# Frequency-domain attention, LayerNorm modulation and a group-routed gated expert feed-forward block

A Trainium2 kernel in raw Bass, and a series of changes to it. Each change is traced through the code, then its result is given.

The kernel normalises and modulates the input, attends over selected frequencies through table matmuls, then routes tokens by a sort and a radix threshold into a gated feed-forward block. TensorE, VectorE, ScalarE, GpSimd and the sync engine each run their own stream, ordered only by counting semaphores. The last phase runs over `NCH` = 8 chunks of 512 tokens with `KT` = 16 hidden tiles each: up and gate matmuls go to banks 0 to 3, the down projection gathers in `bank[4]`, and `shift_out` scales it into `outt`. `turn_back` transposes `outt` into `bank[5]`, `results` adds the residual into `res`, and the sync engine stores `res`. The semaphores `outt_ready`, `back_mm`, `res_ready` and `stored` carry this chain, and an initial increment on each of the last three stands for a chunk before chunk 0.

## The inputs

The reference program's inputs, by name, type and shape:

~~~text
L0_attn_query: float32 [4, 1024, 128]
L0_attn_Wq: float32 [128, 128]
L0_attn_bq: float32 [128]
L0_attn_Wk: float32 [128, 128]
L0_attn_bk: float32 [128]
L0_attn_Wv: float32 [128, 128]
L0_attn_bv: float32 [128]
L0_attn_Wo: float32 [128, 128]
L0_attn_bo: float32 [128]
L0_ffn_Wr: float32 [128, 64]
L0_ffn_br: float32 [64]
L0_ffn_Wup: float32 [64, 128, 32]
L0_ffn_bup: float32 [64, 32]
L0_ffn_Wgate: float32 [64, 128, 32]
L0_ffn_bgate: float32 [64, 32]
L0_ffn_Wdown: float32 [64, 32, 128]
L0_ffn_bdown: float32 [64, 128]
L0_c: float32 [4, 128]
L0_wmod: float32 [128, 768]
~~~

## The kernel

This version passes the check below.

~~~python
from contextlib import ExitStack
import numpy as np
import concourse.bass as bass
from concourse import mybir
ALU = mybir.AluOpType
ACT = mybir.ActivationFunctionType
F32 = mybir.dt.float32
I32 = mybir.dt.int32
AX = mybir.AxisListType
P = 128
B, L, D = 4, 1024, 128
HEADS, DH = 16, 8
KTOP = 64
A = L // P
AH = A // 2
HALF = L // 2
NF = L // 2 + 1
NRE = (HALF // 2 + 1, HALF // 2)
BH = B * HEADS
E, H, G, KSEL = 64, 32, 64, 16
TOK = B * L
TILES = TOK // P
KT = E * H // P
CH = 512
NCH = TOK // CH
TPC = CH // P
HT = TOK // 2
NG = HT // G
GROUPS = TOK // G * KSEL
EPS = 1e-5
RATIO = 16
SHIFTS = (27, 23, 19, 15, 11, 7, 3, 0)
NEVER = 1e30
C_ID, C_ONE, C_SGN, C_SEL, C_EXP = 0, P, 2 * P, 2 * P + 1, 2 * P + 1 + B * BH
C_ALL = C_EXP + B * P
V_C, V_UP, V_GATE, V_ALL = 0, B, B + KT, B + 2 * KT
W_Q, W_K, W_V, W_O, W_L, W_ALL = 0, P, 2 * P, 3 * P, 4 * P, 4 * P + 1
def transform_tables():
    t = np.arange(HALF)[:, None]
    fwd, inv = [], []
    for par in range(2):
        fre = 2 * np.arange(NRE[par])[None, :] + par
        fim = fre[:, 1:HALF // 2] if par == 0 else fre
        are, aim = 2 * np.pi * ((t * fre) % L) / L, 2 * np.pi * ((t * fim) % L) / L
        fwd.append(np.concatenate([np.cos(are), -np.sin(aim)], axis=1))
        weight = np.where((fre == 0) | (fre == HALF), 1.0, 2.0)
        inv.append(np.concatenate([weight * np.cos(are), -2.0 * np.sin(aim)], axis=1).T / L)
    fwd = np.stack(fwd, axis=1).reshape(AH, P, 2, HALF).transpose(1, 0, 2, 3)
    inv = np.concatenate(inv, axis=0).reshape(A, P, HALF).transpose(1, 0, 2)
    return (np.ascontiguousarray(fwd.reshape(P, -1), dtype=np.float32),
            np.ascontiguousarray(inv.reshape(P, -1), dtype=np.float32))
def constants():
    c = np.zeros((P, C_ALL), np.float32)
    c[:, C_ID:C_ID + P] = np.eye(P)
    c[:, C_ONE:C_ONE + P] = 1.0
    c[:, C_SGN] = np.where(np.arange(P) < E, 1.0, -1.0)
    for b in range(B):
        for ch in range(D):
            row = b * HEADS + ch // DH
            c[ch, C_SEL + b * BH + row] = 1.0
            c[row, C_EXP + b * P + ch] = 1.0
    return c
def round_bits():
    bits = np.zeros((len(SHIFTS), RATIO), np.int32)
    for r, s in enumerate(SHIFTS):
        width = (SHIFTS[r - 1] if r else 31) - s
        bits[r] = np.minimum(np.arange(RATIO), 2 ** width - 1).astype(np.int32) << s
    return np.ascontiguousarray(np.broadcast_to(bits.reshape(1, -1), (P, bits.size)))
def build(nc, x, cst, bits, cols, rows, wmod, wqkv, wo, tabf, tabi, wr, br, wup, wgate, wdown, bdown, out):
    with ExitStack() as ctx:
        def sb(name, shape, dt=F32):
            return ctx.enter_context(nc.sbuf_tensor(name, shape, dt))
        def sem(name):
            return ctx.enter_context(nc.semaphore(name))
        bank = [ctx.enter_context(nc.psum_tensor(f"bank{i}", [P, 512], F32)) for i in range(8)]
        x_sb = sb("x_sb", [P, B, A, D])
        xn = sb("xn", [P, A, B, D])
        region_fold = sb("region_fold", [P, 2, AH, B * D])
        fold = region_fold
        h2t = region_fold[:, :, :, :].rearrange("p s a n -> p (s a n)")
        region_table = sb("region_table", [P, 2, HT])
        tabf_sb = region_table[:, :, :].rearrange("p s (a c) -> p (s a c)", a=2).rearrange(
            "p (a s c) -> p a s c", a=AH, s=2)
        keys = region_table
        tabi_sb = sb("tabi_sb", [P, A, HALF])
        region_freq = sb("region_freq", [P, B, 2, HALF])
        xf = region_freq
        flat_freq = region_freq[:, :, :, :].rearrange("p b s n -> p (b s n)")
        prob = flat_freq[:, 0:HT].rearrange("p (j h e) -> p j h e", h=2, e=E)
        probt = flat_freq[:, HT:2 * HT]
        region_q = sb("region_q", [P, B, 2, HALF])
        qf = region_q
        gated = region_q[:, :, :, :].rearrange("p b s n -> p (b s n)")
        of = sb("of", [P, B, 2, HALF])
        vf = sb("vf", [P, B, NF])
        yf = sb("yf", [P, A, B * D])
        cst_sb = sb("cst_sb", [P, C_ALL])
        bits_sb = sb("bits_sb", [P, len(SHIFTS) * RATIO], I32)
        cols_sb = sb("cols_sb", [P, V_ALL])
        rows_sb = sb("rows_sb", [1, W_ALL])
        wmod_sb = sb("wmod_sb", [P, 6 * D])
        wqkv_sb = sb("wqkv_sb", [P, 3, D])
        wo_sb = sb("wo_sb", [P, D])
        wr_sb = sb("wr_sb", [P, E])
        br_sb = sb("br_sb", [P, E])
        wup_sb = sb("wup_sb", [P, KT, P])
        wgate_sb = sb("wgate_sb", [P, KT, P])
        wdown_sb = sb("wdown_sb", [P, KT, D])
        bdown_sb = sb("bdown_sb", [E, D])
        sc = sb("sc", [P, B])
        scb = sb("scb", [P, B, P])
        mods = sb("mods", [P, 6, B])
        camod = sb("camod", [P, 2, B])
        sal = sb("sal", [P, B])
        gsign = sb("gsign", [P, B * D])
        gabs = sb("gabs", [P, B * D])
        gval = sb("gval", [P, B * D])
        gb8 = sb("gb8", [P, B, 2])
        wob = sb("wob", [P, B, D])
        bol = sb("bol", [1, B * D])
        stats = sb("stats", [P, B, A, 6])
        lns = sb("lns", [P, 7, B, 2])
        acc = sb("acc", [P, 2, B, 2])
        qmean = sb("qmean", [P, 2, B])
        top8 = sb("top8", [BH, 8])
        hstat = sb("hstat", [BH, 4])
        sm = sb("sm", [P, 3, 8])
        gsum = sb("gsum", [P, NG])
        gmin = sb("gmin", [P, NG])
        cand = sb("cand", [P, RATIO])
        cnt = sb("cnt", [P, RATIO])
        hit = sb("hit", [P, RATIO])
        tau = sb("tau", [P, 1])
        gpen = sb("gpen", [P, NG])
        vth = sb("vth", [P, 3])
        rden = sb("rden", [P, TILES])
        def carve(region, shape):
            free = list(shape[1:])
            at, size = region[1], int(np.prod(free))
            region[1] += size
            assert region[1] <= region[0].shape[1]
            view = region[0][0:shape[0], at:at + size]
            if len(free) == 2:
                return view.rearrange("p (a b) -> p a b", b=free[1])
            if len(free) == 3:
                return view.rearrange("p (a b c) -> p a b c", b=free[1], c=free[2])
            return view
        before_y = [yf[:, :, :].rearrange("p a n -> p (a n)"), 0]
        sq = carve(before_y, [P, 2, HALF])
        e2 = carve(before_y, [P, 2, NRE[0]])
        mag = carve(before_y, [P, 2, NRE[0]])
        prodqk = carve(before_y, [P, 2, NRE[0]])
        after_y = [yf[:, :, :].rearrange("p a n -> p (a n)"), 0]
        swapped = carve(after_y, [P, HT])
        cmp = carve(after_y, [P, RATIO, NG])
        after_fold = [h2t, 0]
        energy = carve(after_fold, [BH, NF])
        nsel = carve(after_fold, [BH, NF])
        masked = carve(after_fold, [BH, NF])
        attn = carve(after_fold, [BH, NF])
        av = carve(after_fold, [P, NRE[0]])
        after_q = [region_q[:, :, :, :].rearrange("p b s n -> p (b s n)"), 0]
        tsum = carve(after_q, [P, 2, B * D])
        after_of = [of[:, :, :, :].rearrange("p b s n -> p (b s n)"), 0]
        logit = carve(after_of, [P, 2, 8, E])
        silu = carve(after_of, [P, 2, CH])
        glin = carve(after_of, [P, 2, CH])
        after_tabi = [tabi_sb[:, :, :].rearrange("p a n -> p (a n)"), 0]
        hid = carve(after_tabi, [P, 4, CH])
        outt = carve(after_tabi, [P, CH])
        res = carve(after_tabi, [P, TPC, D])
        ident = cst_sb[:, C_ID:C_ID + P]
        ones = cst_sb[:, C_ONE:C_ONE + P]
        ld_c = sem("ld_c")
        ld_x = [sem(f"ld_x{a}") for a in range(AH)]
        ld_mod = sem("ld_mod")
        ld_tabf = sem("ld_tabf")
        ld_w = sem("ld_w")
        ld_tabi = sem("ld_tabi")
        ld_ffn = sem("ld_ffn")
        sc_done = sem("sc_done")
        scb_done = sem("scb_done")
        mod_mm = sem("mod_mm")
        mod_read = sem("mod_read")
        var_ready = sem("var_ready")
        std_ready = sem("std_ready")
        xn_ready = sem("xn_ready")
        plus_ready = sem("plus_ready")
        minus_ready = sem("minus_ready")
        fwd_ready = sem("fwd_ready")
        xf_act = sem("xf_act")
        xf_dve = sem("xf_dve")
        xf_fixed = sem("xf_fixed")
        q_mm = sem("q_mm")
        k_mm = sem("k_mm")
        v_mm = sem("v_mm")
        q_kept = sem("q_kept")
        sq_ready = sem("sq_ready")
        e2_ready = sem("e2_ready")
        mag_ready = sem("mag_ready")
        prod_ready = sem("prod_ready")
        v_kept = sem("v_kept")
        head_sums = sem("head_sums")
        en_read = sem("en_read")
        smax_ready = sem("smax_ready")
        exp_ready = sem("exp_ready")
        attn_ready = sem("attn_ready")
        nsel_ready = sem("nsel_ready")
        qmean_ready = sem("qmean_ready")
        spread = sem("spread")
        oim_ready = sem("oim_ready")
        ore_ready = sem("ore_ready")
        y_mm = sem("y_mm")
        y_act = sem("y_act")
        y_fixed = sem("y_fixed")
        inv_even = sem("inv_even")
        inv_odd = sem("inv_odd")
        inv_read = sem("inv_read")
        tr_mm = sem("tr_mm")
        h2_act = sem("h2_act")
        h2_dve = sem("h2_dve")
        logit_mm = sem("logit_mm")
        logit_read = sem("logit_read")
        centred = sem("centred")
        rexp = sem("rexp")
        prob_ready = sem("prob_ready")
        prob_tr = sem("prob_tr")
        probt_ready = sem("probt_ready")
        cmp_done = sem("cmp_done")
        cnt_mm = sem("cnt_mm")
        gate_half = sem("gate_half")
        gate_dup = sem("gate_dup")
        den_mm = sem("den_mm")
        up_mm = sem("up_mm")
        gate_mm = sem("gate_mm")
        silu_ready = sem("silu_ready")
        gate_used = sem("gate_used")
        hid_ready = sem("hid_ready")
        down_mm = sem("down_mm")
        outt_ready = sem("outt_ready")
        back_mm = sem("back_mm")
        res_ready = sem("res_ready")
        stored = sem("stored")
        dve_chain = sem("dve_chain")
        block = ctx.enter_context(nc.Block())
        def pair(view, a):
            return view[:, :, a:a + AH + 1:AH]
        @block.sync
        def _(sp):
            xv = x.rearrange("b (a p) d -> a p b d", p=P)
            for a in range(AH):
                for t in (a, a + AH):
                    sp.dma_start(x_sb[:, :, t, :], xv[t]).then_inc(ld_x[a], 16)
            sp.dma_start(wqkv_sb[:, :, :], wqkv.rearrange("d (s n) -> d s n", s=3)).then_inc(ld_w, 16)
            sp.dma_start(wo_sb[:, :], wo).then_inc(ld_w, 16)
            sp.dma_start(tabi_sb[:, :, :], tabi.rearrange("p (a n) -> p a n", a=A)).then_inc(ld_tabi, 16)
            sp.dma_start(wr_sb[:, :], wr).then_inc(ld_ffn, 16)
            sp.dma_start(br_sb[:, :], br.partition_broadcast(P)).then_inc(ld_ffn, 16)
            sp.dma_start(bdown_sb[:, :], bdown).then_inc(ld_ffn, 16)
            sp.dma_start(bits_sb[:, :], bits).then_inc(ld_ffn, 16)
            sp.dma_start(wup_sb[:, :, :], wup.rearrange("d (k n) -> d k n", k=KT)).then_inc(ld_ffn, 16)
            sp.dma_start(wgate_sb[:, :, :], wgate.rearrange("d (k n) -> d k n", k=KT)).then_inc(ld_ffn, 16)
            sp.dma_start(wdown_sb[:, :, :], wdown.rearrange("d (k n) -> d k n", k=KT)).then_inc(ld_ffn, 16)
            sp.wait_ge(gate_half, 2)
            sp.dma_start(gated[E:P, 0:HT], gated[0:E, 0:HT]).then_inc(gate_dup, 16)
            sp.dma_start(gated[0:E, HT:TOK], gated[E:P, HT:TOK]).then_inc(gate_dup, 16)
            ov = out.rearrange("b (c j p) d -> (b c) p j d", j=TPC, p=P)
            sp.sem_inc(stored, 16)
            with sp.Fori(0, NCH) as n:
                sp.wait_ge(res_ready, n * TPC + 2 * TPC)
                sp.dma_start(ov[bass.ds(n, 1)].rearrange("o p j d -> (o p) j d"), res[:, :, :]).then_inc(stored, 16)
            sp.wait_ge(stored, 16 * (NCH + 1))
        @block.gpsimd
        def _(pool):
            for a in range(AH):
                pool.wait_ge(xn_ready, a + 1)
                nc.gpsimd.tensor_tensor(fold[:, 1, a, :].rearrange("p (b d) -> p b d", b=B),
                                        xn[:, a], xn[:, a + AH], ALU.subtract).then_inc(minus_ready, 1)
        @block.scalar
        def _(act):
            act.dma_start(cols_sb[:, :], cols).then_inc(ld_c, 16)
            act.dma_start(rows_sb[:, :], rows).then_inc(ld_c, 16)
            act.dma_start(wmod_sb[:, :], wmod).then_inc(ld_mod, 16)
            act.dma_start(cst_sb[:, :], cst).then_inc(ld_c, 16)
            act.dma_start(tabf_sb, tabf.rearrange("p (a s c) -> p a s c", a=AH, s=2)).then_inc(ld_tabf, 16)
            act.wait_ge(ld_c, 48)
            nc.scalar.activation(sc[:, :], cols_sb[:, V_C:V_C + B], ACT.Silu).then_inc(sc_done, 1)
            def std(n):
                act.wait_ge(var_ready, n + 1)
                nc.scalar.activation(lns[:, 5], lns[:, 4], ACT.Sqrt).then_inc(std_ready, 1)
            for a in range(AH):
                std(a)
            for b in range(B):
                act.wait_ge(fwd_ready, 2 * b + 1)
                act.wait_ge(mod_read, 2)
                nc.scalar.activation(xf[:, b, 0, :], bank[2 * b][:, :], ACT.Copy,
                                     scale=camod[:, 0, b:b + 1]).then_inc(xf_act, 1)
            def magnitude(i):
                act.wait_ge(e2_ready, i + 1)
                if i >= 2:
                    act.wait_ge(head_sums, i - 1)
                par = i % 2
                nc.scalar.activation(mag[:, par, 0:NRE[par]], e2[:, par, 0:NRE[par]],
                                     ACT.Sqrt).then_inc(mag_ready, 1)
            for i in range(2 * B):
                b, par = i // 2, i % 2
                n = NRE[par]
                act.wait_ge(q_mm, i + 1)
                nc.scalar.activation(qf[:, b, par, 0:n], bank[par][:, 0:n], ACT.Copy,
                                     accum_out=acc[:, 0, b, par:par + 1])
                nc.scalar.activation(qf[:, b, par, n:HALF], bank[par][:, n:HALF], ACT.Copy,
                                     accum_out=acc[:, 1, b, par:par + 1]).then_inc(q_kept, 1)
                if i >= 2:
                    act.wait_ge(e2_ready, i - 1)
                nc.scalar.activation(sq[:, par, :], bank[par][:, :], ACT.Square).then_inc(sq_ready, 1)
                if i >= 1:
                    magnitude(i - 1)
            magnitude(2 * B - 1)
            act.wait_ge(smax_ready, 1)
            nc.scalar.activation(attn[:, :], masked[:, :], ACT.Exp, bias=hstat[:, 1:2],
                                 scale=1.0 / (DH ** 0.5 + 1e-8), accum_out=hstat[:, 2:3]).then_inc(exp_ready, 1)
            act.wait_ge(qmean_ready, 1)
            for i in range(2 * B):
                par, b = i // B, i % B
                act.wait_ge(spread, i + 1)
                lo = 1 - par
                nc.scalar.activation(of[:, b, par, NRE[par]:HALF], bank[2 + b % 2][:, lo:HALF // 2],
                                     ACT.Copy, scale=qmean[:, 1, b:b + 1]).then_inc(oim_ready, 1)
            for i in range(A):
                act.wait_ge(y_mm, i + 1)
                nc.scalar.copy(yf[:, i, :], bank[4 + i % 4][:, :]).then_inc(y_act, 1)
            for a in range(AH):
                std(AH + a)
            for n in range(0, NCH, 2):
                b = n // 2
                act.wait_ge(tr_mm, n + 1)
                nc.scalar.activation(h2t[:, CH * n:CH * (n + 1)], bank[4 + n % 4][:, :], ACT.Identity,
                                     scale=camod[:, 1, b:b + 1], bias=mods[:, 3, b:b + 1]).then_inc(h2_act, 1)
            for g in range(B):
                act.wait_ge(centred, g + 1)
                nc.scalar.activation(logit[:, g % 2], logit[:, g % 2], ACT.Exp).then_inc(rexp, 1)
            for g in range(4):
                act.wait_ge(prob_tr, g + 1)
                nc.scalar.copy(probt[:, CH * g:CH * (g + 1)], bank[4 + g][:, :]).then_inc(probt_ready, 1)
            def shift_out(n):
                act.wait_ge(down_mm, (n + 1) * KT)
                act.wait_ge(back_mm, n + 1)
                nc.scalar.activation(outt[:, :], bank[4][:, :], ACT.Copy,
                                     scale=gb8[:, :, :].rearrange("p b c -> p (b c)")[:, bass.ds(n, 1)]
                                     ).then_inc(outt_ready, 1)
            def silus(n, first):
                for k in range(KT):
                    if k == 2 and not first:
                        shift_out(n - 1)
                    act.wait_ge(up_mm, n * KT + (k + 1))
                    if not (first and k < 2):
                        act.wait_ge(gate_used, n * KT + (k - 1))
                    nc.scalar.activation(silu[:, k % 2, :], bank[k % 2][:, :], ACT.Silu,
                                         bias=cols_sb[:, V_UP + k:V_UP + k + 1]).then_inc(silu_ready, 1)
            silus(0, True)
            with act.Fori(1, NCH) as n:
                silus(n, False)
            shift_out(NCH - 1)
        @block.vector
        def _(dve):
            steps = [0]
            def link(ins):
                steps[0] += 1
                ins.then_inc(dve_chain, 1)
                dve.wait_ge(dve_chain, steps[0])
            v = nc.vector
            dve.wait_ge(sc_done, 1)
            v.tensor_copy(scb[:, :, :], sc[:, :].unsqueeze(2).broadcast_to([P, B, P])).then_inc(scb_done, 1)
            def ln_stats(a):
                for b in range(B):
                    for t in (a, a + AH):
                        ins = v.bn_stats(stats[:, b, t, :], x_sb[:, b, t, :])
                link(ins)
                st = pair(stats, a)
                me, m2e, mo, m2o = st[:, :, :, 1], st[:, :, :, 2], st[:, :, :, 4], st[:, :, :, 5]
                v.tensor_tensor(lns[:, 0], me, mo, ALU.add)
                v.tensor_tensor(lns[:, 1], me, mo, ALU.subtract)
                link(v.tensor_tensor(lns[:, 2], m2e, m2o, ALU.add))
                v.tensor_scalar(lns[:, 6], lns[:, 0], 0.5, None, ALU.mult)
                v.scalar_tensor_tensor(out=lns[:, 3], in0=lns[:, 1], scalar=0.25, in1=lns[:, 1],
                                       op0=ALU.mult, op1=ALU.mult)
                link(v.tensor_scalar(lns[:, 2], lns[:, 2], 1.0 / D, EPS, ALU.mult, ALU.add))
                v.tensor_tensor(lns[:, 4], lns[:, 3], lns[:, 2], ALU.add).then_inc(var_ready, 1)
            def ln_apply(n, a):
                dve.wait_ge(std_ready, n + 1)
                link(v.reciprocal(lns[:, 5], lns[:, 5]))
                for b in range(B):
                    for s, t in enumerate((a, a + AH)):
                        ins = v.tensor_scalar(xn[:, t, b, :], x_sb[:, b, t, :], lns[:, 6, b, s:s + 1],
                                              lns[:, 5, b, s:s + 1], ALU.subtract, ALU.mult)
                ins.then_inc(xn_ready, 1)
            def modulation():
                dve.wait_ge(mod_mm, 1)
                link(v.tensor_copy(mods[:, :, :], bank[0][:, 0:6 * B].rearrange("p (m b) -> p m b", b=B)))
                v.tensor_scalar(camod[:, 0, :], mods[:, 1, :], 1.0, None, ALU.add)
                v.tensor_scalar(camod[:, 1, :], mods[:, 4, :], 1.0, None, ALU.add)
                v.tensor_scalar(sal[:, :], mods[:, 0, :], float(L), None, ALU.mult)
                link(v.tensor_copy(gval[:, :], bank[1][:, :]))
                dve.sem_inc(mod_read, 1)
                link(away_from_zero(gb8[:, :, 0], mods[:, 5, :], B))
                v.tensor_copy(gb8[:, :, 1], gb8[:, :, 0])
                away_from_zero(gval[:, :], gval[:, :], B * D).then_inc(mod_read, 1)
            def away_from_zero(out_, g, n):
                link(v.tensor_scalar(gsign[:, 0:n], g, 0.0, None, ALU.is_ge))
                v.tensor_scalar(gsign[:, 0:n], gsign[:, 0:n], 2.0, -1.0, ALU.mult, ALU.add)
                link(v.scalar_tensor_tensor(out=gabs[:, 0:n], in0=g, scalar=-1.0, in1=g, op0=ALU.mult, op1=ALU.max))
                return v.scalar_tensor_tensor(out=out_, in0=gabs[:, 0:n], scalar=0.25, in1=gsign[:, 0:n],
                                              op0=ALU.max, op1=ALU.mult)
            for a in range(AH):
                dve.wait_ge(ld_x[a], 32)
                ln_stats(a)
                if a == 0:
                    modulation()
                ln_apply(a, a)
                dve.wait_ge(xn_ready, a + 1)
                v.tensor_tensor(fold[:, 0, a, :].rearrange("p (b d) -> p b d", b=B),
                                xn[:, a], xn[:, a + AH], ALU.add).then_inc(plus_ready, 1)
            dve.wait_ge(ld_w, 32)
            dve.wait_ge(mod_read, 2)
            v.tensor_tensor(wob[:, :, :], wo_sb[:, :].unsqueeze(1).broadcast_to([P, B, D]),
                            gval[:, :].rearrange("p (b d) -> p b d", b=B), ALU.mult)
            link(v.scalar_tensor_tensor(out=bol[:, :].rearrange("p (b d) -> p b d", b=B),
                                        in0=rows_sb[0:1, W_O:W_O + D].unsqueeze(1).broadcast_to([1, B, D]),
                                        scalar=float(L), in1=gval[0:1, :].rearrange("p (b d) -> p b d", b=B),
                                        op0=ALU.mult, op1=ALU.mult))
            for b in range(B):
                dve.wait_ge(fwd_ready, 2 * b + 2)
                v.tensor_scalar(xf[:, b, 1, :], bank[2 * b + 1][:, :], camod[:, 0, b:b + 1], None,
                                ALU.mult).then_inc(xf_dve, 1)
                dve.wait_ge(xf_act, b + 1)
                v.tensor_tensor(xf[:, b, 0, 0:1], xf[:, b, 0, 0:1], sal[:, b:b + 1],
                                ALU.add).then_inc(xf_fixed, 1)
            for i in range(2 * B):
                b, par = i // 2, i % 2
                n = NRE[par]
                if i >= 2:
                    dve.wait_ge(head_sums, i - 1)
                dve.wait_ge(k_mm, i + 1)
                dve.wait_ge(q_kept, i + 1)
                v.tensor_tensor(prodqk[:, par, 0:n], bank[2][:, 0:n], qf[:, b, par, 0:n],
                                ALU.mult).then_inc(prod_ready, 1)
                dve.wait_ge(v_mm, i + 1)
                v.tensor_copy(vf[:, b, par * NRE[0]:par * NRE[0] + n], bank[3][:, 0:n]).then_inc(v_kept, 1)
                dve.wait_ge(sq_ready, i + 1)
                if i >= 2:
                    dve.wait_ge(mag_ready, i - 1)
                if par == 0:
                    v.tensor_copy(e2[:, 0, 0:HALF // 2 + 1:HALF // 2], sq[:, 0, 0:HALF // 2 + 1:HALF // 2])
                    v.tensor_tensor(e2[:, 0, 1:HALF // 2], sq[:, 0, 1:HALF // 2], sq[:, 0, n:HALF],
                                    ALU.add).then_inc(e2_ready, 1)
                else:
                    v.tensor_tensor(e2[:, 1, 0:n], sq[:, 1, 0:n], sq[:, 1, n:HALF],
                                    ALU.add).then_inc(e2_ready, 1)
            v.tensor_tensor(qmean[:, :, :], acc[:, :, :, 0], acc[:, :, :, 1], ALU.add)
            dve.wait_ge(head_sums, 2 * B)
            link(v.tensor_copy(energy[:, 0:NRE[0]], bank[4][0:BH, 0:NRE[0]]))
            link(v.tensor_copy(energy[:, NRE[0]:NF], bank[5][0:BH, 0:NRE[1]]))
            v.tensor_scalar(qmean[:, :, :], qmean[:, :, :], 1.0 / NF, None, ALU.mult).then_inc(qmean_ready, 1)
            for _i in range(KTOP // 8):
                link(v.max(top8[:, :], energy[:, :]))
                link(v.match_replace(energy[:, :], top8[:, :], energy[:, :], -1.0))
            v.tensor_scalar(nsel[:, :], energy[:, :], 0.0, None, ALU.is_ge).then_inc(nsel_ready, 1)
            dve.wait_ge(nsel_ready, 1)
            for s, (lo, hi) in enumerate(((0, NRE[0]), (NRE[0], NF))):
                ins = v.scalar_tensor_tensor(out=masked[:, lo:hi], in0=nsel[:, lo:hi], scalar=-NEVER,
                                             in1=bank[6 + s][0:BH, 0:hi - lo], op0=ALU.mult, op1=ALU.add)
            ins.then_inc(en_read, 1)
            dve.wait_ge(en_read, 1)
            link(v.tensor_reduce(hstat[:, 0:1], masked[:, :], AX.X, ALU.max))
            v.tensor_scalar(hstat[:, 1:2], hstat[:, 0:1], -1.0 / (DH ** 0.5 + 1e-8), None,
                            ALU.mult).then_inc(smax_ready, 1)
            dve.wait_ge(exp_ready, 1)
            link(v.reciprocal(hstat[:, 3:4], hstat[:, 2:3]))
            v.tensor_scalar(attn[:, :], attn[:, :], hstat[:, 3:4], None, ALU.mult).then_inc(attn_ready, 1)
            for i in range(2 * B):
                par, b = i // B, i % B
                n = NRE[par]
                dve.wait_ge(spread, i + 1)
                link(v.tensor_tensor(av[:, 0:n], bank[b % 2][:, 0:n],
                                     vf[:, b, par * NRE[0]:par * NRE[0] + n], ALU.mult))
                dve.wait_ge(oim_ready, i + 1)
                v.scalar_tensor_tensor(out=of[:, b, par, 0:n], in0=bank[2 + b % 2][:, 0:n],
                                       scalar=qmean[:, 0, b:b + 1], in1=av[:, 0:n],
                                       op0=ALU.mult, op1=ALU.add).then_inc(ore_ready, 1)
                dve.wait_ge(ore_ready, i + 1)
            dve.wait_ge(y_act, 1)
            v.tensor_tensor(yf[0:1, 0, :], yf[0:1, 0, :], bol[:, :], ALU.add).then_inc(y_fixed, 1)
            for a in range(AH):
                dve.wait_ge(inv_even, a + 1)
                ev = bank[a % 2][:, :].rearrange("p (b d) -> p b d", b=B)
                od = bank[2 + a % 2][:, :].rearrange("p (b d) -> p b d", b=B)
                ts = [tsum[:, s, :].rearrange("p (b d) -> p b d", b=B) for s in range(2)]
                v.tensor_tensor(ts[0], x_sb[:, :, a, :], ev, ALU.add)
                link(v.tensor_tensor(ts[1], x_sb[:, :, a + AH, :], ev, ALU.add))
                dve.wait_ge(inv_odd, a + 1)
                v.tensor_tensor(x_sb[:, :, a, :], ts[0], od, ALU.add)
                v.tensor_tensor(x_sb[:, :, a + AH, :], ts[1], od, ALU.subtract).then_inc(inv_read, 1)
                dve.wait_ge(inv_read, a + 1)
                ln_stats(a)
                ln_apply(AH + a, a)
            for n in range(1, NCH, 2):
                dve.wait_ge(tr_mm, n + 1)
                v.tensor_scalar(h2t[:, CH * n:CH * (n + 1)], bank[4 + n % 4][:, :], camod[:, 1, n // 2:n // 2 + 1],
                                mods[:, 3, n // 2:n // 2 + 1], ALU.mult, ALU.add).then_inc(h2_dve, 1)
            def bcast(s):
                return s.unsqueeze(2).broadcast_to([P, 8, E])
            def centre(g):
                lg = logit[:, g % 2]
                dve.wait_ge(logit_mm, g + 1)
                v.tensor_tensor(lg, bank[g][:, :].rearrange("p (j e) -> p j e", e=E),
                                br_sb[:, :].unsqueeze(1).broadcast_to([P, 8, E]), ALU.add).then_inc(logit_read, 1)
                dve.wait_ge(logit_read, g + 1)
                link(v.tensor_reduce(sm[:, 0, :], lg, AX.X, ALU.max))
                v.tensor_tensor(lg, lg, bcast(sm[:, 0, :]), ALU.subtract).then_inc(centred, 1)
            def normalise(g):
                lg = logit[:, g % 2]
                dve.wait_ge(rexp, g + 1)
                link(v.tensor_reduce(sm[:, 1, :], lg, AX.X, ALU.add))
                link(v.reciprocal(sm[:, 2, :], sm[:, 1, :]))
                v.tensor_tensor(prob[:, 8 * (g % 2):8 * (g % 2) + 8, g // 2, :], lg, bcast(sm[:, 2, :]),
                                ALU.mult).then_inc(prob_ready, 1)
            centre(0)
            for g in range(1, B):
                centre(g)
                normalise(g - 1)
                dve.wait_ge(prob_ready, g)
            normalise(B - 1)
            for g in range(4):
                dve.wait_ge(probt_ready, g + 1)
                link(v.tensor_scalar(keys[:, 0, CH * g:CH * (g + 1)], probt[:, CH * g:CH * (g + 1)],
                                     cst_sb[:, C_SGN:C_SGN + 1], None, ALU.mult))
            cur = 0
            def exchange(src, dst, dist, mirrored):
                s = keys[:, src, :].rearrange("p (m two d) -> p m two d", two=2, d=dist)
                o = keys[:, dst, :].rearrange("p (m two d) -> p m two d", two=2, d=dist)
                lo, hi = s[:, :, 0, :], s[:, :, 1, :]
                ohi = o[:, :, 1, :]
                if mirrored:
                    hi, ohi = hi[:, :, ::-1], ohi[:, :, ::-1]
                v.tensor_tensor(o[:, :, 0, :], lo, hi, ALU.max)
                link(v.tensor_tensor(ohi, lo, hi, ALU.min))
            dist = 1
            while dist < HT:
                exchange(cur, 1 - cur, dist, True)
                cur = 1 - cur
                d = dist // 2
                while d >= 1:
                    exchange(cur, 1 - cur, d, False)
                    cur = 1 - cur
                    d //= 2
                dist *= 2
            v.tensor_copy(swapped[0:E, :], keys[E:P, cur, :])
            link(v.tensor_copy(swapped[E:P, :], keys[0:E, cur, :]))
            link(v.scalar_tensor_tensor(out=keys[:, 1 - cur, :], in0=swapped[:, :], scalar=-1.0,
                                        in1=keys[:, cur, :], op0=ALU.mult, op1=ALU.max))
            cur = 1 - cur
            d = HT // 2
            while d >= G:
                exchange(cur, 1 - cur, d, False)
                cur = 1 - cur
                d //= 2
            link(v.tensor_scalar(swapped[:, :], keys[:, cur, :], cst_sb[:, C_SGN:C_SGN + 1], None, ALU.mult))
            gv = swapped[:, :].rearrange("p (q g) -> p q g", g=G)
            v.tensor_reduce(gsum[:, :], gv, AX.X, ALU.add)
            v.tensor_reduce(gmin[:, :], gv, AX.X, ALU.min)
            dve.wait_ge(ld_ffn, 112)
            link(v.memset(tau[:, :], 0.0))
            base = steps[0]
            with dve.Fori(0, len(SHIFTS)) as r:
                ti = tau[:, :].bitcast(I32).broadcast_to([P, RATIO])
                v.tensor_tensor(cand[:, :].bitcast(I32), ti, bits_sb[:, bass.ds(r * RATIO, RATIO)],
                                ALU.bitwise_or).then_inc(dve_chain, 1)
                dve.wait_ge(dve_chain, r * 4 + (base + 1))
                v.tensor_tensor(cmp[:, :, :], gsum[:, :].unsqueeze(1).broadcast_to([P, RATIO, NG]),
                                cand[:, :].unsqueeze(2).broadcast_to([P, RATIO, NG]),
                                ALU.is_ge).then_inc(dve_chain, 1)
                dve.wait_ge(dve_chain, r * 4 + (base + 2))
                v.tensor_reduce(cnt[:, :], cmp[:, :, :], AX.X, ALU.add).then_inc(cmp_done, 1)
                dve.wait_ge(cnt_mm, r + 1)
                v.scalar_tensor_tensor(out=hit[:, :], in0=bank[7][:, 0:RATIO], scalar=float(GROUPS),
                                       in1=cand[:, :], op0=ALU.is_ge, op1=ALU.mult).then_inc(dve_chain, 1)
                dve.wait_ge(dve_chain, r * 4 + (base + 3))
                v.tensor_reduce(tau[:, :], hit[:, :], AX.X, ALU.max).then_inc(dve_chain, 1)
                dve.wait_ge(dve_chain, r * 4 + (base + 4))
            steps[0] = base + 4 * len(SHIFTS)
            link(v.tensor_scalar(gpen[:, :], gsum[:, :], tau[:, 0:1], NEVER, ALU.is_lt, ALU.mult))
            link(v.tensor_tensor(gpen[:, :], gpen[:, :], gmin[:, :], ALU.max))
            link(v.tensor_reduce(vth[:, 0:1], gpen[:, :], AX.X, ALU.min))
            v.tensor_copy(vth[0:E, 1:2], vth[E:P, 0:1])
            link(v.tensor_copy(vth[E:P, 1:2], vth[0:E, 0:1]))
            link(v.tensor_tensor(vth[:, 2:3], vth[:, 0:1], vth[:, 1:2], ALU.min))
            dve.wait_ge(probt_ready, 4)
            for s in range(2):
                rows_ = slice(E * s, E * s + E)
                v.scalar_tensor_tensor(out=gated[rows_, HT * s:HT * s + HT], in0=probt[rows_, :],
                                       scalar=vth[rows_, 2:3], in1=probt[rows_, :],
                                       op0=ALU.is_ge, op1=ALU.mult).then_inc(gate_half, 1)
            dve.wait_ge(den_mm, 1)
            link(v.tensor_scalar(rden[:, :], bank[6][:, 0:TILES], 1e-6, None, ALU.add))
            link(v.reciprocal(rden[:, :], rden[:, :]))
            xt = x_sb[:, :, :, :].rearrange("p b a d -> p (b a) d")
            dve.wait_ge(gate_dup, 32)
            def results(n):
                dve.wait_ge(back_mm, n + 2)
                dve.wait_ge(stored, (n + 1) * 16)
                for j in range(TPC):
                    t = bass.ds(n * TPC + j, 1)
                    v.scalar_tensor_tensor(out=res[:, j, :], in0=bank[5][:, P * j:P * (j + 1)],
                                           scalar=rden[:, t],
                                           in1=xt[:, t, :].rearrange("p o d -> p (o d)"),
                                           op0=ALU.mult, op1=ALU.add).then_inc(res_ready, 1)
            def hidden(n, first):
                for k in range(KT):
                    done = n * KT + k
                    dve.wait_ge(gate_mm, done + 1)
                    dve.wait_ge(silu_ready, done + 1)
                    v.scalar_tensor_tensor(out=glin[:, k % 2, :], in0=bank[2 + k % 2][:, :],
                                           scalar=cols_sb[:, V_GATE + k:V_GATE + k + 1], in1=silu[:, k % 2, :],
                                           op0=ALU.add, op1=ALU.mult).then_inc(gate_used, 1)
                    dve.wait_ge(gate_used, done + 1)
                    if not (first and k < 4):
                        dve.wait_ge(down_mm, done - 3)
                    v.tensor_tensor(hid[:, k % 4, :], glin[:, k % 2, :], gated[:, bass.ds(n * CH, CH)],
                                    ALU.mult).then_inc(hid_ready, 1)
                    if k == KT // 2 and not first:
                        results(n - 1)
            dve.sem_inc(res_ready, TPC)
            hidden(0, True)
            with dve.Fori(1, NCH) as n:
                hidden(n, False)
            results(NCH - 1)
        @block.tensor
        def _(pe):
            mm = nc.tensor.matmul
            pe.wait_ge(ld_mod, 16)
            pe.wait_ge(sc_done, 1)
            for m in range(6):
                mm(bank[0][:, B * m:B * (m + 1)], wmod_sb[:, D * m:D * (m + 1)], sc[:, :], start=True, stop=True)
            pe.wait_ge(scb_done, 1)
            for b in range(B):
                last = mm(bank[1][:, D * b:D * (b + 1)], scb[:, b, :], wmod_sb[:, 2 * D:3 * D],
                          start=True, stop=True)
            last.then_inc(mod_mm, 1)
            pe.wait_ge(ld_tabf, 16)
            pe.wait_ge(mod_read, 1)
            for a in range(AH):
                pe.wait_ge(plus_ready, a + 1)
                pe.wait_ge(minus_ready, a + 1)
                for b in range(B):
                    for par in range(2):
                        last = mm(bank[2 * b + par][:, :], fold[:, par, a, D * b:D * (b + 1)],
                                  tabf_sb[:, a, par, :], start=(a == 0), stop=(a == AH - 1))
                        if a == AH - 1:
                            last.then_inc(fwd_ready, 1)
            def project(i):
                b, par = i // 2, i % 2
                n = NRE[par]
                pe.wait_ge(xf_fixed, b + 1)
                pe.wait_ge(xf_dve, b + 1)
                for s, (done, bk, width, w) in enumerate(((q_mm, bank[par], HALF, W_Q), (k_mm, bank[2], n, W_K),
                                                          (v_mm, bank[3], n, W_V))):
                    if i == 0 and s == 1:
                        pe.wait_ge(xf_act, 2)
                    if i == 0 and s == 2:
                        pe.wait_ge(xf_dve, 2)
                    if s == 0 and i >= 2:
                        pe.wait_ge(sq_ready, i - 1)
                    if s == 1 and i >= 1:
                        pe.wait_ge(prod_ready, i)
                    if s == 2 and i >= 1:
                        pe.wait_ge(v_kept, i)
                    last = mm(bk[:, 0:width], wqkv_sb[:, s, :], xf[:, b, par, 0:width],
                              start=True, stop=(par == 1), skip_group_check=True)
                    if par == 0:
                        last = mm(bk[:, 0:1], rows_sb[0:1, w:w + D], rows_sb[0:1, W_L:W_L + 1],
                                  start=False, stop=True, skip_group_check=True)
                    last.then_inc(done, 1)
            def sum_heads(i):
                b, par = i // 2, i % 2
                n = NRE[par]
                sel = cst_sb[:, C_SEL + BH * b:C_SEL + BH * (b + 1)]
                if i == 0:
                    pe.wait_ge(xf_act, B)
                    pe.wait_ge(xf_dve, B)
                pe.wait_ge(mag_ready, i + 1)
                mm(bank[4 + par][0:BH, 0:n], sel, mag[:, par, 0:n], start=(b == 0), stop=(b == B - 1))
                pe.wait_ge(prod_ready, i + 1)
                mm(bank[6 + par][0:BH, 0:n], sel, prodqk[:, par, 0:n], start=(b == 0),
                   stop=(b == B - 1)).then_inc(head_sums, 1)
            pe.wait_ge(ld_w, 32)
            for i in range(2 * B):
                project(i)
                if i >= 1:
                    sum_heads(i - 1)
            sum_heads(2 * B - 1)
            pe.wait_ge(nsel_ready, 1)
            pe.wait_ge(attn_ready, 1)
            for i in range(2 * B):
                par, b = i // B, i % B
                n, lo = NRE[par], par * NRE[0]
                if i >= 2:
                    pe.wait_ge(ore_ready, i - 1)
                    pe.wait_ge(oim_ready, i - 1)
                exp = cst_sb[0:BH, C_EXP + P * b:C_EXP + P * (b + 1)]
                mm(bank[b % 2][:, 0:n], exp, attn[:, lo:lo + n], start=True, stop=True)
                mm(bank[2 + b % 2][:, 0:n], exp, nsel[:, lo:lo + n], start=True, stop=True).then_inc(spread, 1)
            for i in range(A):
                par = i // AH
                pe.wait_ge(ore_ready, B * (par + 1))
                pe.wait_ge(oim_ready, B * (par + 1))
                if i >= 4:
                    pe.wait_ge(y_act, i - 3)
                for b in range(B):
                    last = mm(bank[4 + i % 4][:, D * b:D * (b + 1)], of[:, b, par, P * (i % AH):P * (i % AH + 1)],
                              wob[:, b, :], start=True, stop=True)
                last.then_inc(y_mm, 1)
            pe.wait_ge(ld_tabi, 16)
            pe.wait_ge(y_fixed, 1)
            for a in range(AH):
                if a >= 2:
                    pe.wait_ge(inv_read, a - 1)
                for par, done in enumerate((inv_even, inv_odd)):
                    for i in range(AH * par, AH * (par + 1)):
                        pe.wait_ge(y_act, i + 1)
                        last = mm(bank[2 * par + a % 2][:, :], tabi_sb[:, i, P * a:P * (a + 1)], yf[:, i, :],
                                  start=(i == AH * par), stop=(i == AH * (par + 1) - 1))
                    last.then_inc(done, 1)
            def turn_in(n):
                if n >= 4:
                    pe.wait_ge(h2_act if n % 2 == 0 else h2_dve, (n - 4) // 2 + 1)
                for j in range(TPC):
                    last = nc.tensor.transpose(bank[4 + n % 4][:, P * j:P * (j + 1)],
                                               xn[:, (n % 2) * TPC + j, n // 2, :], ident)
                last.then_inc(tr_mm, 1)
            def logits(n):
                pe.wait_ge(h2_act if n % 2 == 0 else h2_dve, n // 2 + 1)
                for j in range(TPC):
                    c = ((n % 2) * TPC + j) * E
                    last = mm(bank[n // 2][:, c:c + E], h2t[:, CH * n + P * j:CH * n + P * (j + 1)], wr_sb[:, :],
                              start=True, stop=True)
                if n % 2 == 1:
                    last.then_inc(logit_mm, 1)
            pe.wait_ge(xn_ready, A)
            pe.wait_ge(inv_read, AH)
            pe.wait_ge(ld_ffn, 112)
            for n in range(NCH):
                turn_in(n)
                if n >= 2:
                    logits(n - 2)
            logits(NCH - 2)
            logits(NCH - 1)
            pe.wait_ge(prob_ready, B)
            for g in range(4):
                for j in range(4):
                    last = nc.tensor.transpose(bank[4 + g][:, P * j:P * (j + 1)],
                                               prob[:, 4 * g + j, :, :].rearrange("p h e -> p (h e)"), ident)
                last.then_inc(prob_tr, 1)
            pe.wait_ge(probt_ready, 4)
            with pe.Fori(0, len(SHIFTS)) as r:
                pe.wait_ge(cmp_done, r + 1)
                mm(bank[7][:, 0:RATIO], ones, cnt[:, :], start=True, stop=True).then_inc(cnt_mm, 1)
            pe.wait_ge(gate_half, 2)
            pe.wait_ge(gate_dup, 32)
            for t in range(TILES):
                last = mm(bank[6][:, t:t + 1], gated[0:E, P * t:P * (t + 1)], cst_sb[0:E, C_ONE:C_ONE + 1],
                          start=True, stop=True)
            last.then_inc(den_mm, 1)
            def up_gate(n, k, fresh=False):
                rhs = h2t[:, bass.ds(n * CH, CH)]
                if not fresh:
                    pe.wait_ge(silu_ready, n * KT + (k - 1))
                mm(bank[k % 2][:, :], wup_sb[:, k, :], rhs, start=True, stop=True).then_inc(up_mm, 1)
                if not fresh:
                    pe.wait_ge(gate_used, n * KT + (k - 1))
                mm(bank[2 + k % 2][:, :], wgate_sb[:, k, :], rhs, start=True, stop=True).then_inc(gate_mm, 1)
            def turn_back(n):
                pe.wait_ge(outt_ready, n + 1)
                pe.wait_ge(res_ready, (n + 1) * TPC)
                for j in range(TPC):
                    last = nc.tensor.transpose(bank[5][:, P * j:P * (j + 1)], outt[:, P * j:P * (j + 1)], ident)
                last.then_inc(back_mm, 1)
            def chunk(n, first, final):
                for k in range(KT):
                    if k < KT - 2:
                        up_gate(n, k + 2)
                    elif not final:
                        up_gate(n + 1, k + 2 - KT)
                    if k == 0:
                        if not first:
                            pe.wait_ge(outt_ready, n)
                        mm(bank[4][:, :], bdown_sb[:, :], gated[0:E, bass.ds(n * CH, CH)], start=True, stop=False)
                    pe.wait_ge(hid_ready, n * KT + (k + 1))
                    mm(bank[4][:, :], wdown_sb[:, k, :], hid[:, k % 4, :], start=False,
                       stop=(k == KT - 1)).then_inc(down_mm, 1)
                    if k == 4 and not first:
                        turn_back(n - 1)
            pe.sem_inc(back_mm, 1)
            up_gate(0, 0, True)
            up_gate(0, 1, True)
            chunk(0, True, False)
            with pe.Fori(1, NCH - 1) as n:
                chunk(n, False, False)
            chunk(NCH - 1, False, True)
            turn_back(NCH - 1)
def kernel(L0_attn_query, L0_attn_Wq, L0_attn_bq, L0_attn_Wk, L0_attn_bk, L0_attn_Wv, L0_attn_bv, L0_attn_Wo,
           L0_attn_bo, L0_ffn_Wr, L0_ffn_br, L0_ffn_Wup, L0_ffn_bup, L0_ffn_Wgate, L0_ffn_bgate, L0_ffn_Wdown,
           L0_ffn_bdown, L0_c, L0_wmod):
    import concourse.bacc as bacc
    from concourse.bass_utils import run_bass_kernel_spmd
    def arr(v):
        return np.ascontiguousarray(np.asarray(v))
    def unit_tiles(v):
        return arr(v).T.reshape(KT, P).T
    tabf, tabi = transform_tables()
    arrays = {
        "x": arr(L0_attn_query),
        "cst": constants(),
        "bits": round_bits(),
        "cols": arr(np.concatenate([arr(L0_c).T, unit_tiles(L0_ffn_bup), unit_tiles(L0_ffn_bgate)], axis=1)),
        "rows": arr(np.concatenate([arr(L0_attn_bq), arr(L0_attn_bk), arr(L0_attn_bv), arr(L0_attn_bo),
                                    np.full(1, L, np.float32)])[None, :]),
        "wmod": arr(L0_wmod),
        "wqkv": arr(np.concatenate([arr(L0_attn_Wq), arr(L0_attn_Wk), arr(L0_attn_Wv)], axis=1)),
        "wo": arr(L0_attn_Wo),
        "tabf": tabf,
        "tabi": tabi,
        "wr": arr(L0_ffn_Wr),
        "br": arr(L0_ffn_br),
        "wup": arr(arr(L0_ffn_Wup).transpose(1, 2, 0).reshape(D, E * H)),
        "wgate": arr(arr(L0_ffn_Wgate).transpose(1, 2, 0).reshape(D, E * H)),
        "wdown": arr(arr(L0_ffn_Wdown).transpose(1, 0, 2).reshape(KT, P, D).transpose(1, 0, 2).reshape(P, KT * D)),
        "bdown": arr(L0_ffn_bdown),
    }
    nc = bacc.Bacc("TRN2", target_bir_lowering=False, num_devices=1)
    args = [nc.dram_tensor(f"in_{k}", a.shape, mybir.dt.from_np(a.dtype), kind="ExternalInput").ap()
            for k, a in arrays.items()]
    out = nc.dram_tensor("out_y", (B, L, D), F32, kind="ExternalOutput").ap()
    build(nc, *args, out)
    r = run_bass_kernel_spmd(nc, [{f"in_{k}": a for k, a in arrays.items()}], core_ids=[0])
    return r.results[0]["out_y"]
~~~

## The check

Each version is built for the chip and then run in the instruction-level simulator with its race detector on. The run must end, and the outputs must be finite and agree with the reference within bounds. A version can fail by a data race (a PSUM bank conflict among them), a semaphore race, a deadlock, NaN or inf, wrong values, a read of memory that it has not written, or a refusal by the build. The simulator fills memory that was never written with NaN and refuses most reads of bytes that still belong to an earlier tile.

## Change 1, to the kernel above

~~~diff
--- before.py
+++ after.py
@@ -606,8 +606,8 @@
             xt = x_sb[:, :, :, :].rearrange("p b a d -> p (b a) d")
             dve.wait_ge(gate_dup, 32)
             def results(n):
-                dve.wait_ge(back_mm, n + 2)
-                dve.wait_ge(stored, (n + 1) * 16)
+                dve.wait_ge(back_mm, n + 1)
+                dve.wait_ge(stored, n * 16)
                 for j in range(TPC):
                     t = bass.ds(n * TPC + j, 1)
                     v.scalar_tensor_tensor(out=res[:, j, :], in0=bank[5][:, P * j:P * (j + 1)],
~~~

The change lowers both thresholds in `results(n)`, `back_mm` from `n + 2` to `n + 1` and `stored` from `(n + 1) * 16` to `n * 16`, leaving the three initial `sem_inc` calls in place. Two things are to be checked: whether every `results(n)` reads `bank[5]` only after `turn_back(n)` has finished, and whether `res` is rewritten only after the store of chunk `n - 1` has landed.

`turn_back(n - 1)` is issued in `chunk(n)` at `k == 4`. The gate matmul of tile 8 is issued behind it, at `k` = 6, and VectorE waits for that matmul before `results(n - 1)`. The Trainium skill, "TensorE: Matmul & The Clock Gate", says matmuls complete in program order, so `results(0)` to `results(6)` read a finished `bank[5]`. `results(7)` follows the loop, where no gate matmul stands behind `turn_back(7)`. Its `back_mm` threshold of 8 is met by the initial 1 plus seven turns, so that read is unordered.

`sp.sem_inc(stored, 16)` puts `stored` at 16, and store 0 raises it to 32. `results(1)`, reached in `hidden(2)`, waits for 1 * 16 = 16, which holds before any store. Store 0 starts when `res_ready` is 8, after `results(0)`, and reads `res[:, :, :]`. No other wait of VectorE depends on a store, so `results(1)` writes `res[:, j, :]` with nothing ordering it after that read. This race is met six chunks before `results(7)`.

Verdict: it fails with a data race.

Result: the version failed with a data race.

~~~text
RaceCondition: Single-core race (core 0)
WRITE(tabi_sb) without proper synchronization with prior op READ(tabi_sb) that updates stored to 32, but this WRITE only waited on stored >= 16. The prior op is SDMA packets on HWDGE queue of SP (qSPDynamicHW) engines 0,1,2,3,4,5,6,7,8,9,10,11,12,13,14,15 (#20 on engine 0).
Prior Instruction I-88 :  SP DMACopy out=[dt.float32@out_y_set:R[SP_tmp_86][[128, 128], [16384, 4], [1, 128]], R64[SP_bcreg1_lo:SP_bcreg1_hi]] in=[dt.float32@tabi_sb_set+2560:[[4096, 128], [128, 4], [1, 128]], R64[SP_bcreg1_lo:SP_bcreg1_hi]] queue=qSPDynamicHW mode=Copy oob_is_err=True cce_op=AluOpType.bypass single_packet=False ant_dge_precooked=True  update:S[stored]+=16
[cut]
~~~

## Change 2, to the kernel above

~~~diff
--- before.py
+++ after.py
@@ -265,11 +265,10 @@
             sp.dma_start(gated[E:P, 0:HT], gated[0:E, 0:HT]).then_inc(gate_dup, 16)
             sp.dma_start(gated[0:E, HT:TOK], gated[E:P, HT:TOK]).then_inc(gate_dup, 16)
             ov = out.rearrange("b (c j p) d -> (b c) p j d", j=TPC, p=P)
-            sp.sem_inc(stored, 16)
             with sp.Fori(0, NCH) as n:
-                sp.wait_ge(res_ready, n * TPC + 2 * TPC)
+                sp.wait_ge(res_ready, n * TPC + TPC)
                 sp.dma_start(ov[bass.ds(n, 1)].rearrange("o p j d -> (o p) j d"), res[:, :, :]).then_inc(stored, 16)
-            sp.wait_ge(stored, 16 * (NCH + 1))
+            sp.wait_ge(stored, 16 * NCH)
         @block.gpsimd
         def _(pool):
             for a in range(AH):
@@ -344,7 +343,7 @@
                 nc.scalar.copy(probt[:, CH * g:CH * (g + 1)], bank[4 + g][:, :]).then_inc(probt_ready, 1)
             def shift_out(n):
                 act.wait_ge(down_mm, (n + 1) * KT)
-                act.wait_ge(back_mm, n + 1)
+                act.wait_ge(back_mm, n)
                 nc.scalar.activation(outt[:, :], bank[4][:, :], ACT.Copy,
                                      scale=gb8[:, :, :].rearrange("p b c -> p (b c)")[:, bass.ds(n, 1)]
                                      ).then_inc(outt_ready, 1)
@@ -606,8 +605,8 @@
             xt = x_sb[:, :, :, :].rearrange("p b a d -> p (b a) d")
             dve.wait_ge(gate_dup, 32)
             def results(n):
-                dve.wait_ge(back_mm, n + 2)
-                dve.wait_ge(stored, (n + 1) * 16)
+                dve.wait_ge(back_mm, n + 1)
+                dve.wait_ge(stored, n * 16)
                 for j in range(TPC):
                     t = bass.ds(n * TPC + j, 1)
                     v.scalar_tensor_tensor(out=res[:, j, :], in0=bank[5][:, P * j:P * (j + 1)],
@@ -629,7 +628,6 @@
                                     ALU.mult).then_inc(hid_ready, 1)
                     if k == KT // 2 and not first:
                         results(n - 1)
-            dve.sem_inc(res_ready, TPC)
             hidden(0, True)
             with dve.Fori(1, NCH) as n:
                 hidden(n, False)
@@ -780,7 +778,7 @@
                 mm(bank[2 + k % 2][:, :], wgate_sb[:, k, :], rhs, start=True, stop=True).then_inc(gate_mm, 1)
             def turn_back(n):
                 pe.wait_ge(outt_ready, n + 1)
-                pe.wait_ge(res_ready, (n + 1) * TPC)
+                pe.wait_ge(res_ready, n * TPC)
                 for j in range(TPC):
                     last = nc.tensor.transpose(bank[5][:, P * j:P * (j + 1)], outt[:, P * j:P * (j + 1)], ident)
                 last.then_inc(back_mm, 1)
@@ -799,7 +797,6 @@
                        stop=(k == KT - 1)).then_inc(down_mm, 1)
                     if k == 4 and not first:
                         turn_back(n - 1)
-            pe.sem_inc(back_mm, 1)
             up_gate(0, 0, True)
             up_gate(0, 1, True)
             chunk(0, True, False)
~~~

The change removes the initial `sem_inc` on `stored`, `res_ready` and `back_mm`, and lowers the waits on those semaphores by one chunk. Two things are to be checked: whether every wait on the three semaphores still stands for the same finished store, `results` or `turn_back` as before, and whether waits whose threshold becomes zero guard a first use of `outt`, `bank[5]` or `res` with nothing earlier to protect.

The initial increments were 16, `TPC` = 4 and 1, and each threshold drops by the same amount. `n * TPC + TPC` now counts results 0 to n, so store n follows `results(n)`. `results(n)` waits for `back_mm` n + 1, turns 0 to n, and for `stored` 16n, stores 0 to n - 1. `turn_back(n)` waits for 4n, results 0 to n - 1. `shift_out(n)` waits for n turns, the last being `turn_back(n - 1)`. The final 16 * 8 counts all eight stores.

At n = 0 three thresholds are zero. `outt` and `res` are slices of `tabi_sb`, whose last readers are the inverse matmuls. VectorE saw those end through `inv_odd`, before `results(0)`. `shift_out(0)` also waits for `down_mm` 16, raised by matmuls that follow them in TensorE's program order. `bank[5]` was last read by ScalarE's copy into `probt`, and TensorE passes `pe.wait_ge(probt_ready, 4)` long before `turn_back(0)`. No first use has an earlier reader left to wait for.

Verdict: it passes the check.

Result: the version passed the check.

## Change 3, on top of change 2

~~~diff
--- before.py
+++ after.py
@@ -628,6 +628,7 @@
                                     ALU.mult).then_inc(hid_ready, 1)
                     if k == KT // 2 and not first:
                         results(n - 1)
+            dve.sem_inc(res_ready, TPC)
             hidden(0, True)
             with dve.Fori(1, NCH) as n:
                 hidden(n, False)
@@ -789,8 +790,7 @@
                     elif not final:
                         up_gate(n + 1, k + 2 - KT)
                     if k == 0:
-                        if not first:
-                            pe.wait_ge(outt_ready, n)
+                        pe.wait_ge(outt_ready, n)
                         mm(bank[4][:, :], bdown_sb[:, :], gated[0:E, bass.ds(n * CH, CH)], start=True, stop=False)
                     pe.wait_ge(hid_ready, n * KT + (k + 1))
                     mm(bank[4][:, :], wdown_sb[:, k, :], hid[:, k % 4, :], start=False,
~~~

The change adds `dve.sem_inc(res_ready, TPC)` before `hidden(0, True)` and makes the `outt_ready` wait in `chunk` unconditional. Two things are to be checked: whether `res_ready` at `n * TPC + TPC` means that `results(n)` has written all of `res` before its store, and whether `turn_back(n)` overwrites `bank[5]` only after `results(n - 1)` has read it.

`dve.sem_inc(res_ready, TPC)` puts `res_ready` at 4 before `hidden(0, True)`. The sync engine waits for 0 * 4 + 4 = 4 ahead of store 0, so the increment alone releases it. `results(0)` runs only in `hidden(1)`, after tile 8. Store 0 therefore starts reading `res[:, :, :]` before any result exists, and store n in general is released by `results(n - 1)`.

`results(0)` waits for `stored` >= 0, which is no wait, and for `back_mm` >= 1, which depends on TensorE and ScalarE but on no store. Store 0 announces the end of its read by raising `stored` to 16. Nothing makes the first write of `res[:, j, :]` wait for that, so the write races with the read.

The `bank[5]` side holds despite the shifted count. Before `turn_back(n)` TensorE has waited on `hid_ready` for a tile that VectorE, a strict FIFO, produces after `results(n - 1)`: tile 4 of chunk n + 1, or for n = 7 tile 15 of chunk 7. The `outt_ready` wait adds only a zero threshold at n = 0.

Verdict: it fails with a data race.

Result: the version failed with a data race.

~~~text
RaceCondition: Single-core race (core 0)
WRITE(tabi_sb) without proper synchronization with prior op READ(tabi_sb) that updates stored to 16, but this WRITE only waited on stored >= 0. The prior op is SDMA packets on HWDGE queue of SP (qSPDynamicHW) engines 0,1,2,3,4,5,6,7,8,9,10,11,12,13,14,15 (#20 on engine 0).
Prior Instruction I-87 :  SP DMACopy out=[dt.float32@out_y_set:R[SP_tmp_85][[128, 128], [16384, 4], [1, 128]], R64[SP_bcreg1_lo:SP_bcreg1_hi]] in=[dt.float32@tabi_sb_set+2560:[[4096, 128], [128, 4], [1, 128]], R64[SP_bcreg1_lo:SP_bcreg1_hi]] queue=qSPDynamicHW mode=Copy oob_is_err=True cce_op=AluOpType.bypass single_packet=False ant_dge_precooked=True  update:S[stored]+=16
[cut]
~~~

## Change 4, on top of change 2

~~~diff
--- before.py
+++ after.py
@@ -789,14 +789,14 @@
                     elif not final:
                         up_gate(n + 1, k + 2 - KT)
                     if k == 0:
-                        if not first:
-                            pe.wait_ge(outt_ready, n)
+                        pe.wait_ge(outt_ready, n)
                         mm(bank[4][:, :], bdown_sb[:, :], gated[0:E, bass.ds(n * CH, CH)], start=True, stop=False)
                     pe.wait_ge(hid_ready, n * KT + (k + 1))
                     mm(bank[4][:, :], wdown_sb[:, k, :], hid[:, k % 4, :], start=False,
                        stop=(k == KT - 1)).then_inc(down_mm, 1)
                     if k == 4 and not first:
                         turn_back(n - 1)
+            pe.sem_inc(back_mm, 1)
             up_gate(0, 0, True)
             up_gate(0, 1, True)
             chunk(0, True, False)
~~~

The change adds `pe.sem_inc(back_mm, 1)` ahead of the first `up_gate` and makes the `outt_ready` wait in `chunk` unconditional. Two things are to be checked: whether every `results(n)`, inside and after the loop, reads `bank[5]` only after `turn_back(n)` has finished, and whether `shift_out(n)` rewrites `outt` only after `turn_back(n - 1)` has read it.

With `back_mm` starting at 1, the threshold n + 1 in `results(n)` counts only n turns. Inside the loop `results(n)` runs after tile 8 of `hidden(n + 1)`, and the gate matmul it has waited for is issued at `k` = 6, behind `turn_back(n)` at `k == 4`. Matmuls complete in program order, so results 0 to 6 are safe. `results(7)` follows the loop. Its `back_mm` threshold of 8 is 1 plus turns 0 to 6, and `stored` 112 is stores 0 to 6. `turn_back(7)` waits for `outt_ready` 8 and `res_ready` 28, which results 0 to 6 supply. So VectorE's reads of `bank[5]` and TensorE's transposes into it are unordered in both directions: a bank conflict, and reads that can take chunk 6's data.

`shift_out(n)` also waits for `down_mm` (n + 1) * 16. That last matmul of `chunk(n)` comes after `turn_back(n - 1)` in program order, so `outt` is read before it is rewritten. The failure is at the final use of `bank[5]`.

Verdict: it fails with a data race.

Result: the version failed with a data race.

~~~text
PsumBankConflict: PSUM bank conflict (core 0): PE WRITE(bank5) and the earlier DVE READ(bank5) both use PSUM bank 5, partitions 0-31, and nothing orders them: the earlier instruction is DVE instruction #828 and engine PE is only synchronized with DVE instructions through #824. Two engines may not access one 2048-byte PSUM bank within the same 32-partition quadrant at the same time, reads included and whether or not their bytes overlap (here partitions 0-127 on DVE and 0-127 on PE): the bank is one single-ported RAM per partition and the hardware does not arbitrate. On trn2 the NEFF runs to completion and NRT reports TRAINIUM_NC_ERROR_TYPE_PSUM_COLLISION (NRT_EXEC_COMPLETED_WITH_ERR, code 1004), a colliding read can return corrupted data and a colliding Activation or DVE write is mostly dropped; measured for every pairing of a PE write, an Activation read or write and a DVE read or write in one block, clean across quadrants and across banks. Order the two with a semaphore wait, or put them on different banks. (neuron-cc's scheduler fences such pairs, in a pass concourse does not run; Tile serializes the accesses to each PSUM bank.)
[cut]
~~~

## Change 5, to the kernel above

~~~diff
--- before.py
+++ after.py
@@ -344,7 +344,7 @@
                 nc.scalar.copy(probt[:, CH * g:CH * (g + 1)], bank[4 + g][:, :]).then_inc(probt_ready, 1)
             def shift_out(n):
                 act.wait_ge(down_mm, (n + 1) * KT)
-                act.wait_ge(back_mm, n + 1)
+                act.wait_ge(back_mm, n)
                 nc.scalar.activation(outt[:, :], bank[4][:, :], ACT.Copy,
                                      scale=gb8[:, :, :].rearrange("p b c -> p (b c)")[:, bass.ds(n, 1)]
                                      ).then_inc(outt_ready, 1)
@@ -780,7 +780,7 @@
                 mm(bank[2 + k % 2][:, :], wgate_sb[:, k, :], rhs, start=True, stop=True).then_inc(gate_mm, 1)
             def turn_back(n):
                 pe.wait_ge(outt_ready, n + 1)
-                pe.wait_ge(res_ready, (n + 1) * TPC)
+                pe.wait_ge(res_ready, n * TPC)
                 for j in range(TPC):
                     last = nc.tensor.transpose(bank[5][:, P * j:P * (j + 1)], outt[:, P * j:P * (j + 1)], ident)
                 last.then_inc(back_mm, 1)
@@ -791,8 +791,7 @@
                     elif not final:
                         up_gate(n + 1, k + 2 - KT)
                     if k == 0:
-                        if not first:
-                            pe.wait_ge(outt_ready, n)
+                        pe.wait_ge(outt_ready, n)
                         mm(bank[4][:, :], bdown_sb[:, :], gated[0:E, bass.ds(n * CH, CH)], start=True, stop=False)
                     pe.wait_ge(hid_ready, n * KT + (k + 1))
                     mm(bank[4][:, :], wdown_sb[:, k, :], hid[:, k % 4, :], start=False,
~~~

The change lowers the `back_mm` wait in `shift_out` and the `res_ready` wait in `turn_back` by one chunk, keeps the initial increments, and makes the `outt_ready` wait unconditional. Two things are to be checked: whether `turn_back(n - 1)` has read `outt` before `shift_out(n)` rewrites it, and whether `results(n - 1)` has read `bank[5]` before `turn_back(n)` overwrites it.

With the initial 1, `back_mm` >= n in `shift_out(n)` counts only n - 1 turns. The same function also waits for `down_mm` >= (n + 1) * 16, the last down matmul of `chunk(n)`. `turn_back(n - 1)` is issued in that chunk at `k == 4`, ahead of the down matmuls of tiles 5 to 15. Transposes are matmuls, and the Trainium skill, "TensorE: Matmul & The Clock Gate", says these complete in program order, so `outt` has been read.

With the initial 4, `res_ready` >= 4n in `turn_back(n)` counts only results 0 to n - 2. For n up to 6, TensorE has just waited for `hid_ready` 16(n + 1) + 5. VectorE is a strict FIFO and raises that count in `hidden(n + 1)`, after `results(n - 1)` in `hidden(n)`. For n = 7 the count is 128, from tile 15 of `hidden(7)`, behind `results(6)` at tile 8. So `bank[5]` has been read. In `chunk(0, True, False)` the `outt_ready` threshold is 0 and blocks nothing.

Verdict: it passes the check.

Result: the version passed the check.

## Change 6, to the kernel above

~~~diff
--- before.py
+++ after.py
@@ -265,11 +265,10 @@
             sp.dma_start(gated[E:P, 0:HT], gated[0:E, 0:HT]).then_inc(gate_dup, 16)
             sp.dma_start(gated[0:E, HT:TOK], gated[E:P, HT:TOK]).then_inc(gate_dup, 16)
             ov = out.rearrange("b (c j p) d -> (b c) p j d", j=TPC, p=P)
-            sp.sem_inc(stored, 16)
             with sp.Fori(0, NCH) as n:
-                sp.wait_ge(res_ready, n * TPC + 2 * TPC)
+                sp.wait_ge(res_ready, n * TPC + TPC)
                 sp.dma_start(ov[bass.ds(n, 1)].rearrange("o p j d -> (o p) j d"), res[:, :, :]).then_inc(stored, 16)
-            sp.wait_ge(stored, 16 * (NCH + 1))
+            sp.wait_ge(stored, 16 * NCH)
         @block.gpsimd
         def _(pool):
             for a in range(AH):
~~~

The change removes `sp.sem_inc(stored, 16)` and lowers the sync engine's `res_ready` and final `stored` thresholds by one chunk, leaving the other engines as they are. Two things are to be checked: whether `res_ready` at `n * TPC + TPC` means that `results(n)` has filled `res`, and whether the `stored` wait of `(n + 1) * 16` in `results(n)` matches the stores due by then.

VectorE still runs `dve.sem_inc(res_ready, TPC)` before `hidden(0, True)`, so `res_ready` is 4 with no result written. The sync engine's threshold for store 0 is now 0 * 4 + 4 = 4, and the store leaves at once. `res` is columns 2560 to 3071 of `tabi_sb` and still holds the inverse table, so chunk 0 of the output receives table entries. Store n needs 4n + 4, which the initial 4 and results 0 to n - 1 supply, so it never waits for `results(n)`.

`results(n)` waits for `stored` >= (n + 1) * 16, and with no initial 16 this means stores 0 to n. Each rewrite of `res` thus follows the read before it, so there is no race, and the two engines alternate without a deadlock. The pairing is off by one: store n sends the rows of `results(n - 1)` to chunk n. `results(7)` waits for 128, after store 7, and is never stored, while the final wait for 16 * 8 is met. Every output chunk holds wrong data.

Verdict: it gives wrong values.

Result: the version gave wrong values.

~~~text
output 0 (4, 1024, 128): relative error 1.338e+00 (under 2e-2 is asked for); farthest at (1, 0, 12): -0.5547173619270325 for 15.679160118103027
~~~
